# A change to a kernel

A Trainium2 kernel in Tile for eight cores. Each change is traced through the code before it is run; then its result is given, and at the end why.

## The inputs

From the reference program:

~~~python
kernel_name = 'mk_flamingo_gated_d1_seqx_r8_186647'
~~~

The reference program's inputs, by name, type and shape, before any split over the cores:

~~~text
x: bfloat16 [32, 128, 128]
ctx_768: bfloat16 [32, 77, 96]
g_xattn: bfloat16 [1]
g_ffn: bfloat16 [1]
L0_xattn_norm_g: bfloat16 [128]
L0_xattn_norm_b: bfloat16 [128]
L0_xattn_tnorm_g: bfloat16 [96]
L0_xattn_tnorm_b: bfloat16 [96]
L0_xattn_Wq: bfloat16 [128, 128]
L0_xattn_bq: bfloat16 [128]
L0_xattn_Wk: bfloat16 [96, 128]
L0_xattn_bk: bfloat16 [128]
L0_xattn_Wv: bfloat16 [96, 128]
L0_xattn_bv: bfloat16 [128]
L0_ffn_w_router: bfloat16 [128, 8]
L0_ffn_w1: bfloat16 [8, 128, 128]
L0_ffn_w2: bfloat16 [8, 128, 128]
~~~

## The kernel

This version passes the check below.

~~~python
import math
from contextlib import ExitStack
from concourse import mybir
BF = mybir.dt.bfloat16
HF = mybir.dt.float16
F32 = mybir.dt.float32
AF = mybir.ActivationFunctionType
OP = mybir.AluOpType
AX = mybir.AxisListType
ET = mybir.EngineType
EPS = 1e-5
GROUPS = [[0], [1], [2, 3]]
VGROUPS = [[0], [1], [2, 3]]
UPIECES = [(0, 4), (4, 6), (6, 8)]
ORDER = """
hct@H hbq@H iden@G hx1@H msk0@G cen_@D hbv@H msk1@G cen32_@G hw1@H mask_@A htb_@G hx0@H stc.3@D id32@G stc.2@D hnb@H
hg1@G agc.2@D stc.1@D hbk@H stc.0@D hg0@G hwv@H stx.2@D agc.0@D stx.3@D dm.0@P htg_@G hwq@H lnc.0@A agx.3@D agc.3@D
agc.1@D dm.1@P hng@H rsc.0@A stx.1@D lnc.1@A zc_.0@D hwk@H dm.2@P agx.1@D rsc.1@A agx.2@D lnc.2@A hw2@H dm.3@P zc_.1@D
lnx.2@A tc_.0@P rsc.2@A stx.0@D hwr@H rsx.2@A tc_.1@P lnx.1@A dm.4@P zc_.2@G agx.0@D zx_.2@D rsx.1@A pw_.0@P tg0@A
zc_.3@D lnx.0@A tx_.2@P tg1@D dm.5@P cT_.0@D ngf@G rsx.0@A tgf@G w1c_.0@A tc_.2@P tg2@D zx_.0@G tg3@D pv.0@P pc.0@P tg4@D
cT_.1@A zx_.3@D pw_.1@P va.0@A ck.0@D pc.1@P kbd_.0.1@D w1c_.1@A tx_.0@P kbd_.0.2@G tx_.3@P tc_.3@P pv.1@P xT_.0@D dm.6@P
cT_.2@D va.1@A dm.7@P wr32_@G px.0@P xT_.2@A ck.1@D kbd_.0.3@G pc.2@P kbd_.1.1@D xk.0@A kbd_.1.2@D px.3@P ck.2@A
kbd_.1.3@G kbd_.0.0@D S1.0.2@P zx_.1@D xk.3@A S1.0.0@P mx.0.2@D tx_.1@P kbd_.2.2@G pwr@P mx.0.0@D xT_.1@A pv.2@P S1.0.3@P
kbd_.3.1@D kbd_.3.3@G va.2@A px.1@P mx.0.3@D wrc_@A S1.3.1@P S1.0.1@P xk.1@D kbd_.1.0@G nT.0.1@P S1.3.3@P mx.0.1@D
ne.0.1@A S1.1.3@P mx.3.3@D kbd_.2.1@G S2.0.2@P nT.0.0@P mx.1.3@D S1.1.1@P S1.1.2@P ne.0.0@A S2.0.3@P kbd_.2.0@G ex.0.2@A
mx.1.1@D S2.0.0@P mx.1.2@D ex.0.3@A S2.0.1@P kbd_.3.2@G PV.0.2@P mx.3.1@D ex.0.0@A nT.1.1@P PV.0.3@P S1.1.0@P ne.1.1@D
kbd_.3.0@G px.2@P ex.0.1@A kbd_.2.3@D mx.1.0@D S2.1.3@P xk.2@A S1.3.2@P PV.0.0@P ex.1.3@A nT.1.0@P mx.3.2@D S1.3.0@P
S1.2.0@P ne.1.0@A S2.1.2@P mx.3.0@D PV.1.3@P nT.3.1@P PV.0.1@P mx.2.0@D ex.1.2@A S2.1.1@P nT.3.0@P rec.0@D dm.8@P
ex.1.1@A S1.2.2@P x1m.0@D PV.1.2@P S1.2.3@P x1a.0@D ne.3.1@A S2.1.0@P mx.2.2@D tr.0@P PV.1.1@P ex.1.0@A bn.0@D S2.3.2@P
mx.2.3@D S1.2.1@P S2.3.3@P ex.3.2@A ne.3.0@D PV.1.0@P z32.0@D nT.2.1@P ex.3.3@A S2.3.0@P ne.2.1@D z2T.0@G pl.0@P ag.0@D
mx.2.1@D ex.3.0@A S2.2.2@P mxl.0@D ph.0.0@P lm.0@D ln2.0@A rec.1@D nT.2.0@P PV.3.2@P ex.2.2@A S2.3.1@P x1m.1@D PV.3.3@P
ne.2.0@D ph.0.1@P ex.3.1@A x1a.1@G PV.2.2@P S2.2.0@P re2.0@A tr.1@P bn.1@D ex.2.0@A PV.3.1@P S2.2.3@P z32.1@D PV.3.0@P
ag.1@D exx.0@A ph.0.2@P z2T.1@G pl.1@P rec.3@D ln2.1@A me.0@D p1a.0@G S2.2.1@P ex.2.3@A mxl.1@D PV.2.0@P u.0.1@D ex.2.1@A
lm.1@D ph.1.0@P p1r.0@D x1m.3@D ph.1.1@P re2.1@A p1b.0@G u.0.0@D PV.2.1@P PV.2.3@P exx.1@A ph.1.2@P u.0.2@A x1a.3@G
me.1@D rec.2@D pu.0.0@P p1a.1@G u.1.2@A x1m.2@D tr.3@P bn.3@D pu.0.1@P x1a.2@D z32.3@A sq.0.0@A bn.2@D z2T.3@G pl.3@P
p1r.1@D ag.2@D tr.2@P ag.3@D sq.0.1@A p1b.1@G mxl.3@D w2_.0.0@P lm.3@D u.1.1@D ph.3.1@P z32.2@A ln2.3@A w2_.0.1@P u.1.0@D
z2T.2@G re2.3@A pu.1.1@P exx.3@A ph.2.2@P ob_.0@D pl.2@P ln2.2@A p1a.3@G ph.3.0@P me.3@D re2.2@A mxl.2@D bc.0@G pu.1.0@P
u.3.1@A lm.2@D p1r.3@D ph.2.0@P u.3.0@D p1b.3@G ph.3.2@P exx.2@A ph.2.1@P sq.1.0@A u.3.2@D p1a.2@G pu.3.0@P sq.1.1@A
me.2@D w2_.1.0@P u.2.1@D pu.3.1@P sq.3.0@A u.2.2@D w2_.1.1@P u.2.0@D sq.3.1@A pu.2.1@P w2_.3.0@P ob_.1@D sq.2.1@A
pu.2.0@P p1r.2@D w2_.3.1@P p1b.2@G sq.2.0@A ob_.3@D bc.1@G w2_.2.0@P bc.3@G w2_.2.1@P ob_.2@D bc.2@G
""".split()
def input_shard_spec():
    c = ("core_a", "core_b", "hbm")
    return {"x": (c, None, None), "ctx_768": (c, None, None)}
def kernel(tc, ins, outs):
    nc = tc.nc
    x, ctx = ins["x"], ins["ctx_768"]
    out = outs[0]
    NB, T, D = 4, 128, 128
    N, L, H, E = 77, 96, 16, 8
    scale = 1.0 / 8.0 ** 0.5
    eng = {"D": nc.vector, "G": nc.gpsimd, "A": nc.scalar, "H": nc.sync}
    with (
        ExitStack() as ctxs,
        tc.sbuf_pool(name="const", bufs=1) as cp,
        tc.psum_pool(name="ps", bufs=8) as pp,
    ):
        nc.scalar.preload_act_table_set("natural_log_exp_and_others")
        ob = [cp.tile([T, D], BF, name=f"ob{b}") for b in range(NB)]
        every = [cp.tile([64, 8, 2 * D], BF, name=f"every{i}") for i in range(NB)]
        cc = ctxs.enter_context(tc.collective(replica_groups=[list(range(8))], shared_outs=[e[:] for e in every], sems=NB))
        ctxs.enter_context(tc.manual_schedule(engines={ET.PE, ET.DVE, ET.Activation, ET.Pool, ET.SP}))
        xt = [cp.tile([T, D], BF, name="xt0"), cp.tile([T, NB - 1, D], BF, name="xt1")]
        xb = lambda b: xt[0][:] if b == 0 else xt[1][:, b - 1, :]
        ct = cp.tile([N, NB, L], BF, name="ct")
        wq = cp.tile([D, 2, 128], BF, name="wq")
        wk = cp.tile([L + 1, 2, 128], BF, name="wk")
        wv = cp.tile([L + 1, D], BF, name="wv")
        wr = cp.tile([D, E], BF, name="wr")
        w1 = cp.tile([D, E, D], BF, name="w1")
        w2 = cp.tile([D, E, D], BF, name="w2")
        tgb = cp.tile([L, 2], BF, name="tgb")
        ngb = cp.tile([D, 2], BF, name="ngb")
        bq = cp.tile([D, 2, 128], BF, name="bq")
        ones = cp.tile([D, T], HF, name="ones")
        gx = cp.tile([128, 2], BF, name="gx")
        col = lambda k: ins[k].rearrange("(p o) -> p o", o=1)
        row = lambda k: ins[k].rearrange("(o d) -> o d", o=1)
        LOADS = {
            "hct": (ct[:], ctx.rearrange("b n l -> n b l")),
            "hx0": (xt[0][:], x[0]),
            "hx1": (xt[1][:], x[1:NB].rearrange("b t d -> t b d")),
            "hwk": (wk[:L, :, 0:64], ins["L0_xattn_Wk"].rearrange("l (a k) -> l a k", a=2)),
            "hbk": (wk[L:L + 1, :, 0:64], ins["L0_xattn_bk"].rearrange("(o a k) -> o a k", o=1, a=2)),
            "hwq": (wq[:, :, 0:64], ins["L0_xattn_Wq"].rearrange("l (a k) -> l a k", a=2)),
            "hbq": (bq[0:1, :, 0:64], ins["L0_xattn_bq"].rearrange("(o a k) -> o a k", o=1, a=2)),
            "hng": (ngb[:, 0:1], col("L0_xattn_norm_g")),
            "hnb": (ngb[:, 1:2], col("L0_xattn_norm_b")),
            "htg_": (tgb[:, 0:1], col("L0_xattn_tnorm_g")),
            "htb_": (tgb[:, 1:2], col("L0_xattn_tnorm_b")),
            "hwv": (wv[:L, :], ins["L0_xattn_Wv"][:, :]),
            "hbv": (wv[L:L + 1, :], row("L0_xattn_bv")),
            "hwr": (wr[:], ins["L0_ffn_w_router"][:, :]),
            "hw1": (w1[:], ins["L0_ffn_w1"].rearrange("e c d -> c e d")),
            "hw2": (w2[:], ins["L0_ffn_w2"].rearrange("e d c -> d e c")),
            "hg0": (gx[:, 0:1], row("g_xattn").to_broadcast([128, 1])),
            "hg1": (gx[:, 1:2], row("g_ffn").to_broadcast([128, 1])),
        }
        warm = cp.tile([128, 512], HF, name="warm")
        ident = cp.tile([128, 128], HF, name="ident")
        msk = cp.tile([D, 8], HF, name="msk")
        epst = cp.tile([128, 4], F32, name="epst")
        cT = [cp.tile([L + 1, len(g), N], HF, name=f"cT{i}") for i, g in enumerate(GROUPS)]
        vaug = [cp.tile([N, len(g), H, 9], HF, name=f"vaug{i}") for i, g in enumerate(VGROUPS)]
        nm = [[cp.tile([T, 72], HF, name=f"nm{i}{a}") for a in range(2)] for i in range(2)]
        nc.vector.memset(wk[:, :, 64:128], 0.0)
        nc.vector.memset(wk[L:L + 1, :, 64:72], 1.0)
        nc.vector.memset(wq[:, :, 64:128], 0.0)
        nc.vector.memset(bq[:], 0.0)
        nc.vector.memset(ones[:], 1.0)
        nc.vector.memset(ident[:], 1.0)
        nc.vector.memset(msk[:], 1.0)
        nc.vector.memset(warm[:], 0.0)
        nc.vector.memset(epst[:, 0:1], EPS)
        nc.vector.memset(epst[:, 1:2], EPS * EPS)
        nc.vector.memset(epst[:, 2:3], -math.log(2.0))
        for t in cT:
            nc.vector.memset(t[L:L + 1], 1.0)
        for t in vaug:
            nc.vector.memset(t[:, :, :, 8], 1.0)
        for t in nm[0] + nm[1]:
            nc.vector.memset(t[:, 0:64], 0.0)
        def psum(shape, dt, name):
            return pp.tile(shape, dt, name=name, tag="g")
        pw = psum([128, 512], F32, "pw")
        for i in range(7):
            nc.tensor.matmul(pw[:], lhsT=warm[:, 0:128], rhs=warm[:], start=True, stop=True)
        zc = cp.tile([N, NB, L], HF, name="zc")
        zx = cp.tile([T, NB, D], HF, name="zx")
        kT = [cp.tile([D, 2, len(g), N], HF, name=f"kT{i}") for i, g in enumerate(GROUPS)]
        xT = [cp.tile([D, len(g), T], HF, name=f"xT{i}") for i, g in enumerate(GROUPS)]
        q2 = [cp.tile([D, 2, T], HF, name=f"q2{b}") for b in range(NB)]
        mask = cp.tile([D, 8, N], HF, name="mask")
        kbd = [[cp.tile([D, 4, N], HF, name=f"kbd{b}{p}") for p in range(4)] for b in range(NB)]
        gof = {b: (g, i) for g, bs in enumerate(GROUPS) for i, b in enumerate(bs)}
        vof = {b: (g, i) for g, bs in enumerate(VGROUPS) for i, b in enumerate(bs)}
        tg = cp.tile([128, 2], F32, name="tg")
        wr32 = cp.tile([D, E], F32, name="wr32")
        wrc = cp.tile([D, E], F32, name="wrc")
        w1c = [cp.tile([D, 4, D], HF, name=f"w1c{j}") for j in range(2)]
        cen = cp.tile([128, 128], HF, name="cen")
        cen32 = cp.tile([128, 128], F32, name="cen32")
        ident32 = cp.tile([128, 128], F32, name="ident32")
        W = {}
        def sb(key, shape, dt):
            if key not in W:
                W[key] = cp.tile(shape, dt, name="_".join(str(k) for k in key))
            return W[key]
        def pt(key, shape, dt):
            if key not in W:
                W[key] = psum(shape, dt, "_".join(str(k) for k in key))
            return W[key]
        def copy(e, dst, src):
            if e == "A":
                nc.scalar.activation(out=dst, in_=src, func=AF.Identity)
            else:
                eng[e].tensor_copy(out=dst, in_=src)
        OPS = {}
        def op(f):
            OPS[f.__name__] = f
            return f
        @op
        def dm(e, k): nc.tensor.matmul(pw[:], lhsT=warm[:, 0:128], rhs=warm[:], start=True, stop=True)
        @op
        def iden(e):
            nc.gpsimd.affine_select(out=ident[:], in_=ident[:], pattern=[[-1, 128]], base=0,
                                    channel_multiplier=1, compare_op=OP.is_equal, fill=0.0)
        @op
        def msk0(e):
            nc.gpsimd.affine_select(out=msk[0:64], in_=msk[0:64], pattern=[[-8, 8]], base=0,
                                    channel_multiplier=1, compare_op=OP.is_ge, fill=0.0)
            nc.gpsimd.affine_select(out=msk[64:128], in_=msk[64:128], pattern=[[-1, 8]], base=0,
                                    channel_multiplier=1, compare_op=OP.is_equal, fill=0.0)
        @op
        def msk1(e):
            nc.gpsimd.affine_select(out=msk[0:64], in_=msk[0:64], pattern=[[8, 8]], base=7,
                                    channel_multiplier=-1, compare_op=OP.is_ge, fill=0.0)
        @op
        def mask_(e): copy(e, mask[:], msk.rearrange("d (h o) -> d h o", o=1).to_broadcast([D, 8, N]))
        def bst(key, src, np_): nc.vector.bn_stats(out=sb(("st",) + key, [np_, 6], F32)[:], in_=src)
        def bag(key, mv, np_): nc.vector.bn_aggr(out=mv, in_=W[("st",) + key][:])
        def mvt(k, g): return sb(("mv", k, g), [N if k == "c" else T, len(GROUPS[g]), 2], F32)
        def rt(k, g): return sb(("r", k, g), [N if k == "c" else T, len(GROUPS[g])], F32)
        def znorm(e, k, b):
            g, i = gof[b]
            src, dst = (ct[:, b, :], zc[:, b, :]) if k == "c" else (xb(b), zx[:, b, :])
            eng[e].tensor_scalar(out=dst, in0=src, scalar1=mvt(k, g)[:, i, 0:1], scalar2=rt(k, g)[:, i:i + 1],
                                 op0=OP.subtract, op1=OP.mult)
        tgb32 = cp.tile([L, 2], F32, name="tgb32")
        ngb32 = cp.tile([D, 2], F32, name="ngb32")
        @op
        def tgf(e): nc.gpsimd.tensor_copy(out=tgb32[:], in_=tgb[:])
        @op
        def ngf(e): nc.gpsimd.tensor_copy(out=ngb32[:], in_=ngb[:])
        def affine(e, dst, src, v):
            if e == "A":
                v = tgb32 if v is tgb else ngb32
                nc.scalar.activation(out=dst, in_=src, func=AF.Identity, scale=v[:, 0:1], bias=v[:, 1:2])
            else:
                nc.vector.tensor_scalar(out=dst, in0=src, scalar1=v[:, 0:1], scalar2=v[:, 1:2], op0=OP.mult, op1=OP.add)
        @op
        def stc(e, b): bst(("c", b), ct[:, b, :], N)
        @op
        def stx(e, b): bst(("x", b), xb(b), T)
        @op
        def agc(e, b): bag(("c", b), mvt("c", gof[b][0])[:, gof[b][1], :], N)
        @op
        def agx(e, b): bag(("x", b), mvt("x", gof[b][0])[:, gof[b][1], :], T)
        @op
        def lnc(e, g): nc.scalar.activation(out=rt("c", g)[:], in_=mvt("c", g)[:, :, 1], func=AF.Ln, bias=epst[:N, 0:1])
        @op
        def rsc(e, g): nc.scalar.activation(out=rt("c", g)[:], in_=rt("c", g)[:], func=AF.Exp, scale=-0.5)
        @op
        def lnx(e, g): nc.scalar.activation(out=rt("x", g)[:], in_=mvt("x", g)[:, :, 1], func=AF.Ln, scale=1.0 + EPS, bias=epst[:T, 1:2])
        @op
        def rsx(e, g): nc.scalar.activation(out=rt("x", g)[:], in_=rt("x", g)[:], func=AF.Exp, scale=-0.5)
        @op
        def zc_(e, b): znorm(e, "c", b)
        @op
        def zx_(e, b): znorm(e, "x", b)
        @op
        def tc_(e, b):
            g, i = gof[b]
            nc.tensor.transpose(out=pt(("ptc", g), [L, len(GROUPS[g]), N + 1], HF)[:, i, 0:N], in_=zc[:, b, :], identity=ident[:N, :N])
        @op
        def tx_(e, b):
            g, i = gof[b]
            nc.tensor.transpose(out=pt(("ptx", g), [D, len(GROUPS[g]), T], HF)[:, i, :], in_=zx[:, b, :], identity=ident[:])
        @op
        def cT_(e, g): affine(e, cT[g][:L], W[("ptc", g)][:, :, 0:N], tgb)
        @op
        def xT_(e, g): affine(e, xT[g][:], W[("ptx", g)][:], ngb)
        @op
        def pc(e, g):
            p = pt(("pk", g), [D, 2, len(GROUPS[g]), N], F32)
            for a in range(2):
                nc.tensor.matmul(p[:, a], lhsT=wk[:, a, :], rhs=cT[g][:], start=True, stop=True)
        @op
        def px(e, b):
            g, i = gof[b]
            p = pt(("pq", b), [D, 2, T], F32)
            for a in range(2):
                nc.tensor.matmul(p[:, a], lhsT=wq[:, a, :], rhs=xT[g][:, i, :], start=True, stop=False)
                nc.tensor.matmul(p[:, a], lhsT=bq[:, a, :], rhs=ones[:], start=False, stop=True)
        @op
        def ck(e, g): copy(e, kT[g][:], W[("pk", g)][:])
        @op
        def xk(e, b): copy(e, q2[b][:], W[("pq", b)][:])
        @op
        def kbd_(e, b, p):
            g, k = gof[b]
            a, h0 = p // 2, 4 * (p % 2)
            eng[e].tensor_tensor(out=kbd[b][p][:], in0=kT[g][:, a, k, :].rearrange("d (o n) -> d o n", o=1).to_broadcast([D, 4, N]),
                                 in1=mask[:, h0:h0 + 4, :], op=OP.mult)
        @op
        def pv(e, v):
            bs = VGROUPS[v]
            p = pt(("pv", v), [N, len(bs), D], F32)
            for i, b in enumerate(bs):
                g, k = gof[b]
                nc.tensor.matmul(p[:, i, :], lhsT=cT[g][:, k, :], rhs=wv[:], start=True, stop=True)
        @op
        def va(e, v):
            nc.scalar.activation(out=vaug[v][:, :, :, 0:8], in_=W[("pv", v)].rearrange("n b (h d) -> n b h d", d=8), func=AF.Identity,
                                 scale=tg[:N, 0:1])
        @op
        def tg0(e): nc.scalar.activation(out=tg[:], in_=gx[:], func=AF.Exp, scale=2.0)
        @op
        def tg1(e): nc.vector.tensor_scalar(out=tg[:], in0=tg[:], scalar1=1.0, scalar2=None, op0=OP.add)
        @op
        def tg2(e): nc.vector.reciprocal(out=tg[:], in_=tg[:])
        @op
        def tg3(e): nc.vector.tensor_scalar(out=tg[:], in0=tg[:], scalar1=-2.0, scalar2=1.0, op0=OP.mult, op1=OP.add)
        @op
        def tg4(e): nc.vector.tensor_scalar(out=tg[:, 1:2], in0=tg[:, 1:2], scalar1=4.0, scalar2=None, op0=OP.mult)
        @op
        def cen_(e): nc.vector.tensor_scalar(out=cen[:], in0=ident[:], scalar1=-1.0 / 128, scalar2=None, op0=OP.add)
        @op
        def cen32_(e): nc.gpsimd.tensor_copy(out=cen32[:], in_=cen[:])
        @op
        def id32(e): nc.gpsimd.tensor_copy(out=ident32[:], in_=ident[:])
        @op
        def wr32_(e): nc.gpsimd.tensor_copy(out=wr32[:], in_=wr[:])
        @op
        def pw_(e, j): nc.tensor.matmul(pt(("pw1", j), [D, 4, D], F32)[:], lhsT=cen[:], rhs=w1[:, 4 * j:4 * j + 4, :], start=True, stop=True)
        @op
        def w1c_(e, j): copy(e, w1c[j][:], W[("pw1", j)][:])
        @op
        def pwr(e): nc.tensor.matmul(pt(("pwr", 0), [D, E], F32)[:], lhsT=cen32[:], rhs=wr32[:], start=True, stop=True)
        @op
        def wrc_(e): copy(e, wrc[:], W[("pwr", 0)][:])
        @op
        def S1(e, b, p): nc.tensor.matmul(pt(("s1", b, p), [T, 4, N], F32)[:], lhsT=q2[b][:, p // 2, :], rhs=kbd[b][p][:], start=True, stop=True)
        @op
        def mx(e, b, p):
            c = 64 + 4 * (p % 2)
            nc.vector.tensor_reduce(out=nm[b % 2][p // 2][:, c:c + 4], in_=W[("s1", b, p)][:], axis=AX.X, op=OP.max, negate=True)
        @op
        def nT(e, b, a): nc.tensor.matmul(pt(("nT", b, a), [72, T], F32)[:], lhsT=nm[b % 2][a][:], rhs=ident[:], start=True, stop=True)
        @op
        def ne(e, b, a): copy(e, q2[b][64:72, a, :], W[("nT", b, a)][64:72, :])
        @op
        def S2(e, b, q):
            s2 = pt(("s2", b, q), [N, 4, T], F32)
            for j in range(4):
                nc.tensor.matmul(s2[:, j, :], lhsT=kbd[b][q][:, j, :], rhs=q2[b][:, q // 2, :], start=True, stop=True)
        @op
        def ex(e, b, q): nc.scalar.activation(out=sb(("eT", b % 2, q), [N, 4, T], HF)[:], in_=W[("s2", b, q)][:], func=AF.Exp, scale=scale)
        @op
        def PV(e, b, q):
            v, k = vof[b]
            py = pt(("py", b), [T, H, 9], F32)
            for j in range(4):
                nc.tensor.matmul(py[:, 4 * q + j, :], lhsT=W[("eT", b % 2, q)][:, j, :], rhs=vaug[v][:, k, 4 * q + j, :], start=True, stop=True)
        @op
        def rec(e, b): nc.vector.reciprocal(out=sb(("rec", b), [T, H], F32)[:], in_=W[("py", b)][:, :, 8])
        @op
        def x1m(e, b):
            nc.vector.tensor_tensor(out=sb(("x1", b), [T, D], F32).rearrange("t (h d) -> t h d", d=8), in0=W[("py", b)][:, :, 0:8],
                                    in1=W[("rec", b)].rearrange("t (h o) -> t h o", o=1).to_broadcast([T, H, 8]), op=OP.mult)
        @op
        def x1a(e, b): eng[e].tensor_tensor(out=W[("x1", b)][:], in0=W[("x1", b)][:], in1=xb(b), op=OP.add)
        @op
        def tr(e, b): nc.tensor.transpose(out=pt(("pz", b), [T, 144], F32)[:, 0:128], in_=W[("x1", b)][:], identity=ident32[:])
        @op
        def bn(e, b): bst(("2", b), W[("x1", b)][:], T)
        @op
        def ag(e, b): bag(("2", b), sb(("mv2", b), [T, 2], F32)[:], T)
        @op
        def ln2(e, b): nc.scalar.activation(out=sb(("r2", b), [T, 1], F32)[:], in_=W[("mv2", b)][:, 1:2], func=AF.Ln, bias=epst[:, 0:1])
        @op
        def re2(e, b): nc.scalar.activation(out=W[("r2", b)][:], in_=W[("r2", b)][:], func=AF.Exp, scale=-0.5, bias=epst[:, 2:3])
        @op
        def z32(e, b): copy(e, sb(("z32", b), [D, T], F32)[:], W[("pz", b)][:, 0:128])
        @op
        def z2T(e, b): copy(e, sb(("z2T", b), [D, T], HF)[:], W[("z32", b)][:])
        @op
        def pl(e, b): nc.tensor.matmul(W[("pz", b)][:, 128:136], lhsT=W[("z32", b)][:], rhs=wrc[:], start=True, stop=True)
        @op
        def mxl(e, b): nc.vector.max(out=W[("pz", b)][:, 136:144], in_=W[("pz", b)][:, 128:136])
        @op
        def lm(e, b):
            pz = W[("pz", b)]
            nc.vector.tensor_scalar(out=sb(("lm", b), [T, 16], F32)[:], in0=pz[:, 128:144], scalar1=pz[:, 136:137], scalar2=None, op0=OP.subtract)
        @op
        def exx(e, b): nc.scalar.activation(out=sb(("ex", b), [T, 16], F32)[:], in_=W[("lm", b)][:], func=AF.Exp, scale=W[("r2", b)][:, 0:1])
        @op
        def me(e, b):
            l = W[("lm", b)]
            nc.vector.scalar_tensor_tensor(out=sb(("me", b), [T, E], F32)[:], in0=l[:, 0:8], scalar=l[:, 9:10],
                                           in1=W[("ex", b)][:, 0:8], op0=OP.is_ge, op1=OP.mult)
        @op
        def p1a(e, b):
            t = W[("ex", b)]
            nc.gpsimd.tensor_scalar(out=sb(("p1", b), [T, 1], F32)[:], in0=t[:, 9:10], scalar1=t[:, 9:10], scalar2=1.0, op0=OP.mult, op1=OP.add)
        @op
        def p1r(e, b): nc.vector.reciprocal(out=W[("p1", b)][:], in_=W[("p1", b)][:])
        @op
        def p1b(e, b):
            p1, r2 = W[("p1", b)], W[("r2", b)]
            nc.gpsimd.tensor_scalar(out=p1[:], in0=p1[:], scalar1=r2[:, 0:1], scalar2=r2[:, 0:1], op0=OP.mult, op1=OP.mult)
            nc.gpsimd.tensor_tensor(out=p1[:], in0=p1[:], in1=tg[:, 1:2], op=OP.mult)
        @op
        def ph(e, b, j):
            e0, e1 = UPIECES[j]
            nc.tensor.matmul(pt(("ph", b, j), [T, e1 - e0, D], F32)[:], lhsT=W[("z2T", b)][:], rhs=w1c[e0 // 4][:, e0 % 4:e0 % 4 + e1 - e0, :],
                             start=True, stop=True)
        @op
        def u(e, b, j):
            e0, e1 = UPIECES[j]
            n = e1 - e0
            t, ph_, m_ = sb(("u", b % 2, j), [T, n, D], HF), W[("ph", b, j)], W[("me", b)]
            if e == "A":
                for k in range(n):
                    nc.scalar.activation(out=t[:, k, :], in_=ph_[:, k, :], func=AF.Relu, scale=m_[:, e0 + k:e0 + k + 1])
            else:
                nc.vector.scalar_tensor_tensor(out=t[:], in0=ph_[:], scalar=0.0,
                                               in1=m_[:, e0:e1].rearrange("t (e o) -> t e o", o=1).to_broadcast([T, n, D]),
                                               op0=OP.max, op1=OP.mult)
        @op
        def pu(e, b, j):
            p = pt(("pu", b, j), [D, 4, T], HF)
            for i, (e0, e1) in enumerate(UPIECES):
                for k in range(e0, e1):
                    if k // 4 == j:
                        nc.tensor.transpose(out=p[:, k % 4, :], in_=W[("u", b % 2, i)][:, k - e0, :], identity=ident[:])
        @op
        def sq(e, b, j): nc.scalar.activation(out=sb(("u2", b % 2, j), [D, 4, T], BF)[:], in_=W[("pu", b, j)][:], func=AF.Square)
        @op
        def w2_(e, b, j):
            for k in range(4):
                nc.tensor.matmul(pt(("po", b), [T, D], F32)[:], lhsT=W[("u2", b % 2, j)][:, k, :], rhs=w2[:, 4 * j + k, :],
                                 start=(j == 0 and k == 0), stop=(j == 1 and k == 3))
        @op
        def ob_(e, b):
            nc.vector.scalar_tensor_tensor(out=ob[b][:], in0=W[("po", b)][:], scalar=W[("p1", b)][:, 0:1], in1=W[("x1", b)][:],
                                           op0=OP.mult, op1=OP.add)
        @op
        def bc(e, b):
            cc.remote_dma_broadcast_einops(every[b][:], ob[b][:], remote_sem=cc.sems[b],
                                           repeat="R (a k) c -> S a R (k c)", sizes={"k": 2})
            cc.wait_inc(cc.sems[b], 16, acquire=[every[b][:]])
            nc.sync.dma_start(out=out.rearrange("(r b) (a k) d -> b a r (k d)", b=NB, k=2)[b], in_=every[b][:])
        for item in ORDER:
            name, e = item.split("@")
            name, *idx = name.split(".")
            if name in LOADS:
                dst, src = LOADS[name]
                eng[e].dma_start(out=dst, in_=src)
            else:
                OPS[name](e, *(int(k) for k in idx))
~~~

## The check

Each version is built for the chip and then run in the instruction-level simulator with its race detector on. The run must end, and the outputs must be finite and agree with the reference within bounds. A version can fail by a data race, a semaphore race, a deadlock, NaN or inf, wrong values, a read of memory that it has not written, or a refusal by the build. The simulator fills memory that was never written with NaN and refuses most reads of bytes that still belong to an earlier tile. Tile gives a tile its slot at its first write; tiles of one tag take their slots in the order in which the code first writes them, while other ready work may be reordered; a deadlock over slots is found when the kernel is built.

## Change 1, to the kernel above

~~~diff
--- before.py
+++ after.py
@@ -1,6 +1,7 @@
 import math
 from contextlib import ExitStack
-from concourse import mybir
+from concourse import bass, mybir
+from concourse.replica_groups import get_cc_xor_peer_info
 BF = mybir.dt.bfloat16
 HF = mybir.dt.float16
 F32 = mybir.dt.float32
@@ -13,31 +14,31 @@
 VGROUPS = [[0], [1], [2, 3]]
 UPIECES = [(0, 4), (4, 6), (6, 8)]
 ORDER = """
-hct@H hbq@H iden@G hx1@H msk0@G cen_@D hbv@H msk1@G cen32_@G hw1@H mask_@A htb_@G hx0@H stc.3@D id32@G stc.2@D hnb@H
-hg1@G agc.2@D stc.1@D hbk@H stc.0@D hg0@G hwv@H stx.2@D agc.0@D stx.3@D dm.0@P htg_@G hwq@H lnc.0@A agx.3@D agc.3@D
-agc.1@D dm.1@P hng@H rsc.0@A stx.1@D lnc.1@A zc_.0@D hwk@H dm.2@P agx.1@D rsc.1@A agx.2@D lnc.2@A hw2@H dm.3@P zc_.1@D
-lnx.2@A tc_.0@P rsc.2@A stx.0@D hwr@H rsx.2@A tc_.1@P lnx.1@A dm.4@P zc_.2@G agx.0@D zx_.2@D rsx.1@A pw_.0@P tg0@A
-zc_.3@D lnx.0@A tx_.2@P tg1@D dm.5@P cT_.0@D ngf@G rsx.0@A tgf@G w1c_.0@A tc_.2@P tg2@D zx_.0@G tg3@D pv.0@P pc.0@P tg4@D
-cT_.1@A zx_.3@D pw_.1@P va.0@A ck.0@D pc.1@P kbd_.0.1@D w1c_.1@A tx_.0@P kbd_.0.2@G tx_.3@P tc_.3@P pv.1@P xT_.0@D dm.6@P
-cT_.2@D va.1@A dm.7@P wr32_@G px.0@P xT_.2@A ck.1@D kbd_.0.3@G pc.2@P kbd_.1.1@D xk.0@A kbd_.1.2@D px.3@P ck.2@A
-kbd_.1.3@G kbd_.0.0@D S1.0.2@P zx_.1@D xk.3@A S1.0.0@P mx.0.2@D tx_.1@P kbd_.2.2@G pwr@P mx.0.0@D xT_.1@A pv.2@P S1.0.3@P
-kbd_.3.1@D kbd_.3.3@G va.2@A px.1@P mx.0.3@D wrc_@A S1.3.1@P S1.0.1@P xk.1@D kbd_.1.0@G nT.0.1@P S1.3.3@P mx.0.1@D
-ne.0.1@A S1.1.3@P mx.3.3@D kbd_.2.1@G S2.0.2@P nT.0.0@P mx.1.3@D S1.1.1@P S1.1.2@P ne.0.0@A S2.0.3@P kbd_.2.0@G ex.0.2@A
-mx.1.1@D S2.0.0@P mx.1.2@D ex.0.3@A S2.0.1@P kbd_.3.2@G PV.0.2@P mx.3.1@D ex.0.0@A nT.1.1@P PV.0.3@P S1.1.0@P ne.1.1@D
-kbd_.3.0@G px.2@P ex.0.1@A kbd_.2.3@D mx.1.0@D S2.1.3@P xk.2@A S1.3.2@P PV.0.0@P ex.1.3@A nT.1.0@P mx.3.2@D S1.3.0@P
-S1.2.0@P ne.1.0@A S2.1.2@P mx.3.0@D PV.1.3@P nT.3.1@P PV.0.1@P mx.2.0@D ex.1.2@A S2.1.1@P nT.3.0@P rec.0@D dm.8@P
-ex.1.1@A S1.2.2@P x1m.0@D PV.1.2@P S1.2.3@P x1a.0@D ne.3.1@A S2.1.0@P mx.2.2@D tr.0@P PV.1.1@P ex.1.0@A bn.0@D S2.3.2@P
-mx.2.3@D S1.2.1@P S2.3.3@P ex.3.2@A ne.3.0@D PV.1.0@P z32.0@D nT.2.1@P ex.3.3@A S2.3.0@P ne.2.1@D z2T.0@G pl.0@P ag.0@D
-mx.2.1@D ex.3.0@A S2.2.2@P mxl.0@D ph.0.0@P lm.0@D ln2.0@A rec.1@D nT.2.0@P PV.3.2@P ex.2.2@A S2.3.1@P x1m.1@D PV.3.3@P
-ne.2.0@D ph.0.1@P ex.3.1@A x1a.1@G PV.2.2@P S2.2.0@P re2.0@A tr.1@P bn.1@D ex.2.0@A PV.3.1@P S2.2.3@P z32.1@D PV.3.0@P
-ag.1@D exx.0@A ph.0.2@P z2T.1@G pl.1@P rec.3@D ln2.1@A me.0@D p1a.0@G S2.2.1@P ex.2.3@A mxl.1@D PV.2.0@P u.0.1@D ex.2.1@A
-lm.1@D ph.1.0@P p1r.0@D x1m.3@D ph.1.1@P re2.1@A p1b.0@G u.0.0@D PV.2.1@P PV.2.3@P exx.1@A ph.1.2@P u.0.2@A x1a.3@G
-me.1@D rec.2@D pu.0.0@P p1a.1@G u.1.2@A x1m.2@D tr.3@P bn.3@D pu.0.1@P x1a.2@D z32.3@A sq.0.0@A bn.2@D z2T.3@G pl.3@P
-p1r.1@D ag.2@D tr.2@P ag.3@D sq.0.1@A p1b.1@G mxl.3@D w2_.0.0@P lm.3@D u.1.1@D ph.3.1@P z32.2@A ln2.3@A w2_.0.1@P u.1.0@D
-z2T.2@G re2.3@A pu.1.1@P exx.3@A ph.2.2@P ob_.0@D pl.2@P ln2.2@A p1a.3@G ph.3.0@P me.3@D re2.2@A mxl.2@D bc.0@G pu.1.0@P
-u.3.1@A lm.2@D p1r.3@D ph.2.0@P u.3.0@D p1b.3@G ph.3.2@P exx.2@A ph.2.1@P sq.1.0@A u.3.2@D p1a.2@G pu.3.0@P sq.1.1@A
-me.2@D w2_.1.0@P u.2.1@D pu.3.1@P sq.3.0@A u.2.2@D w2_.1.1@P u.2.0@D sq.3.1@A pu.2.1@P w2_.3.0@P ob_.1@D sq.2.1@A
-pu.2.0@P p1r.2@D w2_.3.1@P p1b.2@G sq.2.0@A ob_.3@D bc.1@G w2_.2.0@P bc.3@G w2_.2.1@P ob_.2@D bc.2@G
+hct@H hbq@H iden@G hx1@H msk0@G cen_@D msk1@G cen32_@G hbv@H mask_@A htb_@G hw1@H stc.3@D id32@G stc.1@D hx0@H hg1@G
+stc.2@D agc.2@D stc.0@D hg0@G agc.0@D hbk@H agc.3@D agc.1@D lnc.0@A dm.0@P htg_@G hnb@H stx.2@D lnc.1@A stx.3@D rsc.1@A
+dm.1@P hwq@H rsc.0@A agx.3@D lnc.2@A stx.1@D zc_.1@G hng@H dm.2@P rsc.2@A agx.1@D zc_.0@D hwv@H lnx.1@A zc_.3@D dm.3@P
+zc_.2@D rsx.1@A hwk@H tc_.1@P tc_.3@P agx.2@D zx_.1@G tc_.2@P hw2@H tc_.0@P stx.0@D dm.4@P tg0@A lnx.2@A agx.0@D hwr@H
+pw_.0@P cT_.0@D rsx.2@A tgf@G lnx.0@A tg1@D dm.5@P zx_.2@D zx_.3@G rsx.0@A pw_.1@P w1c_.0@A tg2@D tg3@D cT_.2@D tx_.2@P
+pc.0@P w1c_.1@A cT_.1@D ngf@G zx_.0@G pc.2@P tg4@D ck.0@A pv.0@P pc.1@P ck.2@A tx_.1@P kbd_.0.1@D pv.2@P kbd_.0.3@G
+ck.1@D xT_.1@A tx_.0@P tx_.3@P pv.1@P kbd_.2.2@D dm.6@P xT_.2@A kbd_.1.2@D kbd_.1.3@G px.1@P kbd_.2.1@D dm.7@P va.1@A
+xk.1@D px.3@P va.0@A wr32_@G dm.8@P kbd_.2.0@G xT_.0@D va.2@A S1.1.3@P kbd_.1.1@D xk.3@A px.0@P kbd_.3.1@D kbd_.3.3@G
+mx.1.3@D S1.1.1@P S1.1.2@P xk.0@A S1.3.1@P mx.1.1@D pwr@P kbd_.1.0@G S1.0.3@P mx.1.2@D S1.3.3@P wrc_@A S1.0.1@P mx.3.1@D
+nT.1.1@P kbd_.0.2@G mx.3.3@D S1.1.0@P ne.1.1@A px.2@P mx.1.0@D S2.1.3@P kbd_.3.2@G S1.0.2@P xk.2@D ex.1.3@A nT.1.0@P
+S2.1.2@P mx.0.2@D kbd_.3.0@G ne.1.0@A S1.3.2@P mx.0.1@D ex.1.2@A PV.1.3@P S1.2.0@P S2.1.1@P mx.0.3@D S1.3.0@P mx.2.0@D
+S1.2.2@P ex.1.1@A nT.0.1@P PV.1.2@P S2.1.0@P mx.2.2@D ne.0.1@A PV.1.1@P mx.3.0@D ex.1.0@A S2.0.2@P S2.0.3@P kbd_.0.0@D
+ex.0.2@A kbd_.2.3@D nT.3.0@P PV.1.0@P S1.0.0@P mx.3.2@D S1.2.3@P ne.3.0@A ex.0.3@A mx.0.0@D PV.0.2@P S2.3.0@P mx.2.3@D
+nT.0.0@P ex.3.0@A nT.3.1@P S2.3.1@P ne.0.0@D nT.2.1@P rec.1@D PV.0.3@P ex.3.1@A S2.0.0@P ne.2.1@D x1m.1@D S2.2.2@P
+ex.0.0@A x1a.1@G PV.3.1@P S2.0.1@P ex.2.2@A PV.0.0@P bn.1@D tr.1@P S2.2.3@P ex.0.1@A z32.1@D PV.2.2@P PV.3.0@P ag.1@D
+S1.2.1@P z2T.1@G ln2.1@A PV.0.1@P mx.2.1@D pl.1@P ex.2.3@A ph.1.0@P mxl.1@D re2.1@A ph.1.1@P lm.1@D ne.3.1@A PV.2.3@P
+rec.0@D nT.2.0@P exx.1@A x1m.0@D S2.3.2@P ph.1.2@P me.1@D x1a.0@G ne.2.0@D S2.3.3@P ex.3.2@A u.1.1@D p1a.1@G S2.2.0@P
+bn.0@D ex.3.3@A PV.3.2@P p1r.1@D tr.0@P ag.0@D u.1.0@D S2.2.1@P ex.2.0@A p1b.1@G PV.3.3@P ex.2.1@A rec.3@D pu.1.0@P
+x1m.3@D ln2.0@A PV.2.0@P x1a.3@D z32.0@A PV.2.1@P re2.0@A bn.3@D tr.3@P sq.1.0@A z2T.0@G rec.2@D pl.0@P x1m.2@D ph.0.0@P
+z32.3@A mxl.0@D u.1.2@A lm.0@D x1a.2@G pl.3@P ag.3@D ph.0.1@P z2T.3@G exx.0@A bn.2@D ln2.3@A pu.1.1@P p1a.0@G ag.2@D
+ph.3.1@P re2.3@A mxl.3@D ph.3.0@P me.0@D ln2.2@A u.0.1@D w2_.1.0@P re2.2@A ph.0.2@P p1r.0@D sq.1.1@A lm.3@D u.0.0@D
+ph.3.2@P p1b.0@G tr.2@P exx.3@A u.0.2@A w2_.1.1@P z32.2@D p1a.3@G me.3@D pu.0.0@P z2T.2@G ob_.1@D pl.2@P u.3.1@A p1r.3@D
+u.3.2@D ph.2.2@P bc.1@G ph.2.0@P sq.0.0@A mxl.2@D p1b.3@G pu.0.1@P lm.2@D u.3.0@D ph.2.1@P exx.2@A w2_.0.0@P sq.0.1@A
+p1a.2@G pu.3.1@P me.2@D u.2.1@D pu.3.0@P u.2.2@A w2_.0.1@P u.2.0@D sq.3.0@A pu.2.1@P ob_.0@D sq.3.1@A pu.2.0@P p1r.2@D
+bc.0@G w2_.3.0@P sq.2.0@A p1b.2@G w2_.3.1@P sq.2.1@A ob_.3@D w2_.2.0@P bc.3@G w2_.2.1@P ob_.2@D bc.2@G
 """.split()
 def input_shard_spec():
     c = ("core_a", "core_b", "hbm")
@@ -78,8 +79,6 @@
         row = lambda k: ins[k].rearrange("(o d) -> o d", o=1)
         LOADS = {
             "hct": (ct[:], ctx.rearrange("b n l -> n b l")),
-            "hx0": (xt[0][:], x[0]),
-            "hx1": (xt[1][:], x[1:NB].rearrange("b t d -> t b d")),
             "hwk": (wk[:L, :, 0:64], ins["L0_xattn_Wk"].rearrange("l (a k) -> l a k", a=2)),
             "hbk": (wk[L:L + 1, :, 0:64], ins["L0_xattn_bk"].rearrange("(o a k) -> o a k", o=1, a=2)),
             "hwq": (wq[:, :, 0:64], ins["L0_xattn_Wq"].rearrange("l (a k) -> l a k", a=2)),
@@ -96,13 +95,14 @@
             "hg0": (gx[:, 0:1], row("g_xattn").to_broadcast([128, 1])),
             "hg1": (gx[:, 1:2], row("g_ffn").to_broadcast([128, 1])),
         }
+        halves = {"hx0": (xt[0], x[0].rearrange("(a k) d -> k a d", k=2)), "hx1": (xt[1], x[1:NB].rearrange("b (a k) d -> k a b d", k=2))}
         warm = cp.tile([128, 512], HF, name="warm")
         ident = cp.tile([128, 128], HF, name="ident")
         msk = cp.tile([D, 8], HF, name="msk")
         epst = cp.tile([128, 4], F32, name="epst")
         cT = [cp.tile([L + 1, len(g), N], HF, name=f"cT{i}") for i, g in enumerate(GROUPS)]
         vaug = [cp.tile([N, len(g), H, 9], HF, name=f"vaug{i}") for i, g in enumerate(VGROUPS)]
-        nm = [[cp.tile([T, 72], HF, name=f"nm{i}{a}") for a in range(2)] for i in range(2)]
+        nm = [[cp.tile([T, 72], HF, name=f"nm{i}{a}") for a in range(2)] for i in range(NB)]
         nc.vector.memset(wk[:, :, 64:128], 0.0)
         nc.vector.memset(wk[L:L + 1, :, 64:72], 1.0)
         nc.vector.memset(wq[:, :, 64:128], 0.0)
@@ -118,7 +118,7 @@
             nc.vector.memset(t[L:L + 1], 1.0)
         for t in vaug:
             nc.vector.memset(t[:, :, :, 8], 1.0)
-        for t in nm[0] + nm[1]:
+        for t in sum(nm, []):
             nc.vector.memset(t[:, 0:64], 0.0)
         def psum(shape, dt, name):
             return pp.tile(shape, dt, name=name, tag="g")
@@ -294,9 +294,9 @@
         @op
         def mx(e, b, p):
             c = 64 + 4 * (p % 2)
-            nc.vector.tensor_reduce(out=nm[b % 2][p // 2][:, c:c + 4], in_=W[("s1", b, p)][:], axis=AX.X, op=OP.max, negate=True)
-        @op
-        def nT(e, b, a): nc.tensor.matmul(pt(("nT", b, a), [72, T], F32)[:], lhsT=nm[b % 2][a][:], rhs=ident[:], start=True, stop=True)
+            nc.vector.tensor_reduce(out=nm[b][p // 2][:, c:c + 4], in_=W[("s1", b, p)][:], axis=AX.X, op=OP.max, negate=True)
+        @op
+        def nT(e, b, a): nc.tensor.matmul(pt(("nT", b, a), [72, T], F32)[:], lhsT=nm[b][a][:], rhs=ident[:], start=True, stop=True)
         @op
         def ne(e, b, a): copy(e, q2[b][64:72, a, :], W[("nT", b, a)][64:72, :])
         @op
@@ -305,13 +305,13 @@
             for j in range(4):
                 nc.tensor.matmul(s2[:, j, :], lhsT=kbd[b][q][:, j, :], rhs=q2[b][:, q // 2, :], start=True, stop=True)
         @op
-        def ex(e, b, q): nc.scalar.activation(out=sb(("eT", b % 2, q), [N, 4, T], HF)[:], in_=W[("s2", b, q)][:], func=AF.Exp, scale=scale)
+        def ex(e, b, q): nc.scalar.activation(out=sb(("eT", b, q), [N, 4, T], HF)[:], in_=W[("s2", b, q)][:], func=AF.Exp, scale=scale)
         @op
         def PV(e, b, q):
             v, k = vof[b]
             py = pt(("py", b), [T, H, 9], F32)
             for j in range(4):
-                nc.tensor.matmul(py[:, 4 * q + j, :], lhsT=W[("eT", b % 2, q)][:, j, :], rhs=vaug[v][:, k, 4 * q + j, :], start=True, stop=True)
+                nc.tensor.matmul(py[:, 4 * q + j, :], lhsT=W[("eT", b, q)][:, j, :], rhs=vaug[v][:, k, 4 * q + j, :], start=True, stop=True)
         @op
         def rec(e, b): nc.vector.reciprocal(out=sb(("rec", b), [T, H], F32)[:], in_=W[("py", b)][:, :, 8])
         @op
@@ -369,7 +369,7 @@
         def u(e, b, j):
             e0, e1 = UPIECES[j]
             n = e1 - e0
-            t, ph_, m_ = sb(("u", b % 2, j), [T, n, D], HF), W[("ph", b, j)], W[("me", b)]
+            t, ph_, m_ = sb(("u", b, j), [T, n, D], HF), W[("ph", b, j)], W[("me", b)]
             if e == "A":
                 for k in range(n):
                     nc.scalar.activation(out=t[:, k, :], in_=ph_[:, k, :], func=AF.Relu, scale=m_[:, e0 + k:e0 + k + 1])
@@ -383,13 +383,13 @@
             for i, (e0, e1) in enumerate(UPIECES):
                 for k in range(e0, e1):
                     if k // 4 == j:
-                        nc.tensor.transpose(out=p[:, k % 4, :], in_=W[("u", b % 2, i)][:, k - e0, :], identity=ident[:])
-        @op
-        def sq(e, b, j): nc.scalar.activation(out=sb(("u2", b % 2, j), [D, 4, T], BF)[:], in_=W[("pu", b, j)][:], func=AF.Square)
+                        nc.tensor.transpose(out=p[:, k % 4, :], in_=W[("u", b, i)][:, k - e0, :], identity=ident[:])
+        @op
+        def sq(e, b, j): nc.scalar.activation(out=sb(("u2", b, j), [D, 4, T], BF)[:], in_=W[("pu", b, j)][:], func=AF.Square)
         @op
         def w2_(e, b, j):
             for k in range(4):
-                nc.tensor.matmul(pt(("po", b), [T, D], F32)[:], lhsT=W[("u2", b % 2, j)][:, k, :], rhs=w2[:, 4 * j + k, :],
+                nc.tensor.matmul(pt(("po", b), [T, D], F32)[:], lhsT=W[("u2", b, j)][:, k, :], rhs=w2[:, 4 * j + k, :],
                                  start=(j == 0 and k == 0), stop=(j == 1 and k == 3))
         @op
         def ob_(e, b):
@@ -397,14 +397,24 @@
                                            op0=OP.mult, op1=OP.add)
         @op
         def bc(e, b):
-            cc.remote_dma_broadcast_einops(every[b][:], ob[b][:], remote_sem=cc.sems[b],
-                                           repeat="R (a k) c -> S a R (k c)", sizes={"k": 2})
-            cc.wait_inc(cc.sems[b], 16, acquire=[every[b][:]])
-            nc.sync.dma_start(out=out.rearrange("(r b) (a k) d -> b a r (k d)", b=NB, k=2)[b], in_=every[b][:])
+            for arm in tc.SwitchCoreId([ET.Pool, ET.SP], n=256):
+                r = arm.logical % 8
+                peers = [get_cc_xor_peer_info(arm.logical - r + k, k, node_id_4=arm.node_id_4) for k in range(8)]
+                to = peers[r]
+                moves = [([bass.Src(ob[b][64 * k:64 * k + 64, :])],
+                          [bass.Dst(every[b][:, r, k * D:k * D + D], rid=to.peer_routing_id, pnc=to.peer_pid, write_sem=cc.sems[b].sem)])
+                         for k in range(2)]
+                cc.remote_dma_fused([bass.RemoteDMATransfer(dma_engine_mask=to.peer_dma_mask, pieces=moves)])
+                if r == 0:
+                    cc.wait_inc(cc.sems[b], sum(bin(p.peer_dma_mask).count("1") for p in peers), acquire=[every[b][:]])
+                    nc.sync.dma_start(out=out.rearrange("(r b) (a k) d -> b a r (k d)", b=NB, k=2)[b], in_=every[b][:])
         for item in ORDER:
             name, e = item.split("@")
             name, *idx = name.split(".")
-            if name in LOADS:
+            if name in halves:
+                for k in range(2):
+                    eng[e].dma_start(out=halves[name][0][64 * k:64 * k + 64], in_=halves[name][1][k])
+            elif name in LOADS:
                 dst, src = LOADS[name]
                 eng[e].dma_start(out=dst, in_=src)
             else:
~~~

### Trace

1. Diff in order.
 - Imports: `bass`, `get_cc_xor_peer_info`.
 - `ORDER`: new issue order, some engines changed.
 - `LOADS`/`halves`: `hx0`, `hx1` become two DMAs each, 64 partitions, tokens permuted.
 - `nm`: eight tiles, indexed by b, all memset.
 - `eT`, `u`, `u2`: keyed by b instead of b % 2.
 - `bc`: broadcast replaced by sends to one core inside `tc.SwitchCoreId`; `wait_inc` and the output DMA only for `r == 0`.
 - Item loop: branch for `halves`.

2. Token layout. `"(a k) d -> k a d"` with k=2 puts token 2a+k on partition 64k+a. First: k=0, a=0 is token 0 on partition 0. Middle: token 65 is k=1, a=32, partition 96. Last: token 127 on partition 127. The source `[k]` of `hx1` has dims a b d, 64×3×128, matching `xt[1][64:128]`. Is any op dependent on token order? Scores, max, softmax, router and FFN treat each token alone; the transposes only carry the order along. `bc` sends `ob[b][64k+a]` to `every[b][a, r, k*D:...]`, and the output view `(a k) d -> a r (k d)` writes it to token 2a+k of row 4r+b. The permutation is undone exactly.

3. Split loads and readers: both halves write the tile before `stx.*` reads it in `ORDER` (`hx0` precedes `stx.0`, `hx1` precedes `stx.2`). Full coverage of 128 partitions, so no unwritten bytes.

4. Growth of SBUF per partition: eT adds 8 × 1024 B, u adds 2 × 2048 B, u2 adds 2 × 2048 B, nm adds 4 × 144 B, about 16.6 KiB. The largest others are `every` at 16 KiB and kbd at about 9.6 KiB; the sum stays far under the 208 KiB that the Trainium skill gives as usable. Per-b names also remove reuse hazards between b and b+2.

5. Do statistics precede uses? `stc`, then `agc.0..3`, `lnc`, `rsc`; `zc_.1@G` follows `rsc.1`, `zc_.3` and `zc_.2` follow `rsc.2`. `agx.1`, `lnx.1`, `rsx.1` precede `zx_.1`; `agx.2` and `agx.3` precede `lnx.2`; `agx.0` precedes `lnx.0`, and `rsx.0` precedes `zx_.0`. `ngf` precedes `xT_.1@A`; `tgb` is loaded before `cT_.0@D`. The moved Pool ops read only SBUF, so the ban on Pool in PSUM is kept; `ck.0@A`, `ck.2@A`, `ne.2.0@D` and `z32.2@D` read PSUM on engines that may.

6. Attention order. Is any S1 issued before its kbd or xk? S1.1.3 follows kbd_.1.3 and xk.1; S1.0.2 follows `kbd_.0.2@G`; S1.0.0 follows `kbd_.0.0@D`; S1.2.1, the last, follows kbd_.2.1. nT.1.1 follows mx.1.3 and mx.1.2; nT.0.0 follows mx.0.0 and mx.0.1; nT.2.0 follows mx.2.0 and mx.2.1. S2.1.2 comes before `ne.1.0`, which looks early, but q//2 = 1 needs only `ne.1.1`, already issued. S2.3.2 follows ne.3.1 and S2.2.0 follows ne.2.0. Each PV has its ex before it; rec.1, rec.0, rec.3, rec.2 each follow all four PV of their b.

7. FFN order. me.b follows exx.b, which follows re2.b. pu.1.0 needs only piece 0 (u.1.0), issued; pu.1.1 follows u.1.1 and u.1.2; pu.0.1 follows u.0.1 and u.0.2. p1b.b precedes ob_.b in all four cases, and every w2_ follows its sq. Dependencies agree with source order.

8. PSUM slots: can tag `g` with 8 slots lock? `pw` lives to dm.8.
 - Start: pw, ptc1, ptc2, ptc0, pw1.0 are 5; after cT_.1 pw, ptx2, pk0 remain, 3. Around pv.2: pw, ptx2, pv0, pk1, ptx1, pv2, 6. After va.2: pq3 alone.
 - Middle: at S2.1.0: S1.3.2, py1, S1.3.0, S1.2.2, nT.0.1, S2.1.0, 6.
 - At S1.2.1: py0, nT.3.1, py3, pz1, S2.2.3, py2, S1.2.1, 7. mx.2.1 and ex.2.3 bring 5; ph.1.0 and ph.1.1 bring 7; lm.1 and ne.3.1 bring 5.
 - nT.2.0, then x1m.0, then S2.3.2 and ph.1.2 give 7; ne.2.0 gives 6, S2.3.3 gives 7, ex.3.2 and u.1.1 give 5.
 - Late: at ph.0.2: pz3, ph00, pu11, ph31, ph30, po1, ph02, 7; sq.1.1, lm.3, u.0.0 bring 4. The tail stays at 6 or less.
 Peak 7 of 8, with each release earlier in the list, so the slots make no cycle.

9. Accumulation: px and w2_ keep `start` first in their own bank; py and pz receive separate `start=True` writes to disjoint columns, and the Trainium skill states that such a flag clears bits over the bank, not data. Nothing there is lost.

10. `bc` routing. For logical 5: r=5, base 0; `peers[k]` describes core k with xor k, so (0+k)^k = 0. `to = peers[5]` therefore reaches core 0. For r=0 it is the core itself; for r=7 it is again 0. Each core writes slice r of `every[b]` on core 0: eight disjoint slices times two k halves of 64×128, covering [64, 8, 256]. Source partitions 64k..64k+63 and destination partitions 0..63 both have 64 rows.

11. Does the wait count match? Core 0 waits for the sum of set mask bits over all eight senders: one increment per engine per sender's fused transfer. Both pieces name `cc.sems[b].sem`. Were the semaphore raised per piece, the total would be twice the sum and the wait could pass early. The fused call's body is left out; the sum fits one completion per engine for one `RemoteDMATransfer`. Each b has its own semaphore, so increments of different b cannot mix.

12. Does Pool's `bc.1`, placed before `p1b.3` and `p1b.2`, hang core 0? Other cores send without waiting on core 0's later work, so even a Pool wait ends. Cores 1..7 neither wait nor read `every`, so their unwritten tiles are never read.

13. Only core 0 now writes `out`. Is that enough for the check? Formerly every core wrote it all. Which core's copy is compared is not printed; core 0 does write every row, (r b) from 0 to 31.

14. Forecast: a pass is the likelier outcome. The riskiest new access is the output DMA's read of `every[b]` on core 0, closed by `cc.wait_inc(cc.sems[b], sum(...), acquire=[every[b][:]])` if the fused transfer signals once per engine. Residual risks are that signal count, and other cores' output copies.

Verdict before the run: it passes the check (chance of passing: 69 in 100).

### Result

The version passed the check.

## Why change 1 passed

A near version read memory that it had not written, or went out of bounds:

~~~text
concourse.bass_interp.WorkerFailure: Worker process crashed during simulation: 4 (exit code 1), 7 (exit code 1)
Worker 4 raised RuntimeError: Attempt to read data for sbuf tensor every1_106 (id: 11) accessed memory that's uninitialized
(The other workers' errors are in this exception's `raised`, and on stderr.)
~~~

From that version to this one (the hunks that bear on the fault; one other is left out):

~~~diff
--- before.py
+++ after.py
@@ -398,5 +398,5 @@
         @op
         def bc(e, b):
-            for arm in tc.SwitchCoreId([ET.Pool], n=256):
+            for arm in tc.SwitchCoreId([ET.Pool, ET.SP], n=256):
                 r = arm.logical % 8
                 peers = [get_cc_xor_peer_info(arm.logical - r + k, k, node_id_4=arm.node_id_4) for k in range(8)]
@@ -408,5 +408,5 @@
                 if r == 0:
                     cc.wait_inc(cc.sems[b], sum(bin(p.peer_dma_mask).count("1") for p in peers), acquire=[every[b][:]])
-            nc.sync.dma_start(out=out.rearrange("(r b) (a k) d -> b a r (k d)", b=NB, k=2)[b], in_=every[b][:])
+                    nc.sync.dma_start(out=out.rearrange("(r b) (a k) d -> b a r (k d)", b=NB, k=2)[b], in_=every[b][:])
         for item in ORDER:
             name, e = item.split("@")
~~~

The riskiest place is the read of `every[b]`. Every send goes to `to = peers[r]`, which is core 0, so only core 0's `every[b]` is ever written; the copies on cores 1 to 7 stay unwritten. In the passing version the `nc.sync.dma_start(out=out.rearrange(...)` stands under `if r == 0:`, inside the arms, with `ET.SP` added to the switch. Only core 0 reads, and `acquire=[every[b][:]]` makes that read wait for the count from all eight senders. The `wait_inc` itself executes nothing.

The near version had the same sends and the same `wait_inc`, but its output DMA stood after the loop over arms, so all eight cores ran it. The join pads the count in the arms that announced nothing, so cores 1 to 7 were not held there and read bytes no one had sent. The message fits: worker 4 crashed reading uninitialized `every1_106`, worker 7 crashed too, and `bc.1` is the first `bc` in `ORDER`. That the other cores' reads would fail as well is likely; the message names only 4 and 7.

The deciding rule, a read of never-written memory, comes from the check and the message; who writes the bytes comes from the code. The chip itself was not run.

The trace in hindsight. Step 12 decided it: "Cores 1..7 neither wait nor read `every`, so their unwritten tiles are never read", resting on step 10's routing to core 0. Recounted and correct: about 16.6 KiB of SBUF growth, a PSUM peak of 7 of 8 slots, 32 output rows. Step 11 rested on the fused call's unprinted body and step 13 on the unprinted comparison. The pass settles in the simulator that the announced total matches the signals and that core 0's output alone suffices for this check. Step 12's thought of a Pool wait was only hypothetical: this `wait_inc` holds no engine.

To carry over. When a broadcast to all cores becomes a gather onto one, and the other cores do not write the destination themselves, check that every later read of it runs only on the receiving core, behind its wait.
